# A change to a kernel

A Trainium2 kernel in Tile for eight cores. Each change is traced through the code before it is run; then its result is given, and at the end why.

## The inputs

From the reference program:

~~~python
kernel_name = 'mk_macaron_d1_jaxref_r2_626f07'
~~~

The reference program's inputs, by name, type and shape, before any split over the cores:

~~~text
L0_attn_x: bfloat16 [2, 2048, 1024]
L0_attn_w_attn: bfloat16 [3072, 1024]
L0_attn_w_o: bfloat16 [1024, 1024]
L0_ffn_in_gamma: bfloat16 [1024]
L0_ffn_in_beta: bfloat16 [1024]
L0_ffn_agg_w: bfloat16 [1024, 1024]
L0_ffn_agg_b: bfloat16 [1024]
L0_ffn_pn_gamma: bfloat16 [1024]
L0_ffn_pn_beta: bfloat16 [1024]
L0_ffn_d1_w: bfloat16 [1024, 4096]
L0_ffn_d1_b: bfloat16 [4096]
L0_ffn_d2_w: bfloat16 [4096, 1024]
L0_ffn_d2_b: bfloat16 [1024]
L0_ffn_bc_w: bfloat16 [1024, 1024]
L0_ffn_bc_b: bfloat16 [1024]
L0_ffn_gate_w: bfloat16 [1024, 1024]
L0_ffn_gate_b: bfloat16 [1024]
L0_ffn_out_gamma: bfloat16 [1024]
L0_ffn_out_beta: bfloat16 [1024]
~~~

## The kernel

This version passes the check below. Parts that the changes do not touch are left out, as marked.

~~~python
from concourse import mybir, bass, libnrt
from concourse.libnrt import PhysicalAddress
import concourse.replica_groups as rg
from concourse.masks import make_identity
bf = mybir.dt.bfloat16
f32 = mybir.dt.float32
i32 = mybir.dt.int32
AF = mybir.ActivationFunctionType
ALU = mybir.AluOpType
AX = mybir.AxisListType
G8 = [list(range(8))]
EIGHT = ("core_a", "core_b", "hbm")
D = 1024
DEP = mybir.DependencyInfo(mybir.DependencyClass.Sync, mybir.DependencyReason.DATA)
RM = 0.78125
MAGIC = 520671183.0
CA = 2.04186918
CC = 1.87373318
def input_shard_spec():
    return {
        "L0_attn_w_o": (("core_a", "core_b"), None),
        "L0_ffn_agg_w": (EIGHT, None),
        "L0_ffn_d1_w": (None, EIGHT),
        "L0_ffn_d1_b": (EIGHT,),
        "L0_ffn_d2_w": (EIGHT, None),
        "L0_ffn_bc_w": (None, EIGHT),
        "L0_ffn_bc_b": (EIGHT,),
    }
import json
REC = []
CUR = None
class Sim:
    SLOTS = {"mm": 6}
    LAT = {"p": 0.2, "a": 0.2, "v": 0.13, "g": 0.25}
    def __init__(self, t0):
        self.cur = {k: t0 for k in "pavg"}
        self.tok, self.q, self.tol = {}, {k: [] for k in "pavg"}, {"p": 0.1, "a": 0.05, "v": 0.04, "g": 0.3}
        self.allocs = {k: [] for k in self.SLOTS}
        self.freed = {}
        self.dma = t0 + 2.0
        self.now = t0
        self.cols, self.warm, self.by = {}, {}, {}
        self.kick = 1.6
        self.dummy, self.dname, self.D0, self.D1 = None, None, 24.0, 152.0
    def add(self, q, name, dur, deps, fn, takes=None, frees=None):
        self.q[q].append((name, dur, deps, fn, takes, frees))
        REC.append(["add", q, name, dur, list(deps), takes, str(frees) if frees else None])
    def rank(self, sinks):
        units = {u[0]: (q, u) for q in self.q for u in self.q[q]}
        succ = {}
        for nm, (q, u) in units.items():
            for d in u[2]:
                succ.setdefault({"AGA": "sendA", "AGC": "sendC"}.get(d, d), []).append(nm)
        memo = {}
        def r(nm):
            if nm not in memo:
                q, u = units[nm]
                memo[nm] = u[1] + max([sinks.get(nm, 0.0)] + [r(x) + (6.5 if nm[:4] == "send" else 0.0 if units[x][0] == q == "p" else self.LAT[q]) for x in succ.get(nm, [])])
            return memo[nm]
        boost = lambda q, u: 12.0 if u[5] or u[0][1:3] == "gb" else 8.0 if q == "p" and not u[4] else 0.0
        for q in self.q:
            self.q[q].sort(key=lambda u: -r(u[0]) - boost(q, u))
    def start(self, q, u):
        name, dur, deps, fn, takes, frees = u
        st = self.cur[q]
        for d in deps:
            if d not in self.tok:
                return None
            st = max(st, self.tok[d] - (0.2 if q == "p" and self.by.get(d) == "p" else 0.0))
        if takes:
            al = self.allocs[takes]
            if len(al) >= self.SLOTS[takes]:
                k = al[-self.SLOTS[takes]]
                if k not in self.freed:
                    return None
                st = max(st, self.freed[k])
        return st
    def clock(self, n):
        if n not in self.warm:
            busy = self.cols.get(n - 1, 0) >= 3060
            self.warm[n] = 0 if not busy else (1 if self.clock(n - 1) == 1.625 else 2)
        return (1.625, 0.8125, 1.0)[self.warm[n]]
    def dur(self, q, u, st):
        if q != "p" or u[1] < 0.2 or u[0].startswith("p") or u[0].startswith("fold"):
            return u[1]
        return u[1] * self.clock(int(st / 3.41333))
    def put(self, q, u, st):
        name, dur, deps, fn, takes, frees = u
        dur = self.dur(q, u, st)
        if q == "p" and u[1] >= 0.2:
            n = int((st + dur / 2) / 3.41333)
            self.cols[n] = self.cols.get(n, 0) + u[1] / 0.000513
        fn()
        self.now = max(self.now, st)
        self.cur[q] = st + dur
        self.tok[name] = st + dur + self.LAT[q]
        self.by[name] = q
        if takes:
            self.allocs[takes].append(name)
        if frees:
            self.freed[frees] = self.tok[name]
    def best(self, lim):
        top = None
        for q in "vapg":
            pick, held = None, 1e9
            for k, u in enumerate(self.q[q]):
                st = self.start(q, u)
                if st is None:
                    continue
                tol = self.tol[q]
                if q == "p" and self.clock(int(st / 3.41333)) > 1.5 and sum(v[1] for v in self.q["p"] if self.start(q, v) is not None) > 1.0:
                    tol = self.kick
                if st + self.dur(q, u, st) > min(lim.get(q, 1e9) + tol, held + (0.02 if q == "v" else 0.15)):
                    continue
                if pick is None or st < pick[0] - 0.01:
                    pick = (st, k)
                    held = min(held, st)
                if st <= self.cur[q] + 0.01:
                    break
            if pick and (top is None or pick[0] < top[0]):
                top = (pick[0], q, pick[1])
        return top
    def idle(self, top, until, lim):
        st = self.cur["p"]
        n = int(st / 3.41333)
        if not self.dummy or self.tok.get("ldg0", 1e9) > st or not self.D0 < st < self.D1 or (top and top[0] < st) or st >= until:
            return False
        d = 0.2627 * self.clock(n)
        nxt = [self.start("p", u) for u in self.q["p"]]
        if st + d > min([lim.get("p", 1e9)] + [a for a in nxt if a is not None]) - 0.05:
            return False
        al = self.allocs["mm"]
        if self.dname not in al[-self.SLOTS["mm"] :]:
            if len(al) >= self.SLOTS["mm"] and self.freed.get(al[-self.SLOTS["mm"]], 1e9) > st:
                return False
            self.dname = f"dummy{len(al)}"
            al.append(self.dname)
            self.dummy(True)
        self.dummy(False)
        self.cols[n] = self.cols.get(n, 0) + 512
        self.cur["p"] = self.freed[self.dname] = st + d
        return True
    def fill(self, until, lim):
        while True:
            b = self.best(lim)
            if self.idle(b, until, lim):
                continue
            if b is None or b[0] >= until:
                return
            st, q, k = b
            self.put(q, self.q[q].pop(k), st)
    def chain(self, items, ready):
        rec = [[e, dur, lat, [], bool(side)] for e, dur, lat, fn, side in items]
        REC.append(["chain", rec, ready])
        def wrap(k, f):
            def g():
                global CUR
                CUR = rec[k][3]
                b4 = set(self.tok)
                f()
                for kk in set(self.tok) - b4:
                    if kk not in [x[0] for x in CUR]:
                        CUR.append(["@" + kk, self.tok[kk] - self.now])
                CUR = None
            return g
        items = [(e, dur, lat, wrap(k, fn), side) for k, (e, dur, lat, fn, side) in enumerate(items)]
        for n, (e, dur, lat, fn, side) in enumerate(items):
            lim, t = {}, ready
            for e2, d2, l2, _, s2 in items[n : n + 60]:
                e2 = "g" if e2 == "x" else e2
                lim.setdefault(e2, t)
                if not s2:
                    t += d2 + l2
            st = max(ready, self.cur["g" if e == "x" else e])
            self.fill(st, lim)
            st = max(ready, self.cur["g" if e == "x" else e])
            self.now = max(self.now, st)
            if e == "x":
                b = max(st + 0.5, self.dma)
                self.dma = b + 0.2
                self.cur["g"] = st + 0.1
                fn()
                ready = b + 0.2 + 0.27
            else:
                fn()
                self.cur[e] = st + dur
                if not side:
                    ready = st + dur + lat
        return ready
    def load(self, name, mb):
        if CUR is None:
            REC.append(["load", name, mb])
        else:
            CUR.append([name, mb])
        self.dma = max(self.dma, self.now + 1.3) + mb * 3.15
        self.tok[name] = self.dma + 1.5
    def run(self, *names):
        while any((not names or u[0] in names) for q in self.q.values() for u in q):
            b = self.best({})
            if self.idle(b, 1e9, {}):
                continue
            assert b is not None, [(u[0], [d for d in u[2] if d not in self.tok]) for q in self.q.values() for u in q]
            st, q, k = b
            self.put(q, self.q[q].pop(k), st)
def _phys(logical, arm):
    return PhysicalAddress.from_phys(
        libnrt.logical_to_physical_core_id(logical, arm.node_id_4), node_id=arm.node_id_4
    )
def kernel(tc, ins, outs):
    nc = tc.nc
    out = outs[0].rearrange("b t d -> (b t) d")
    X = ins["L0_attn_x"]
    X2 = X.rearrange("b t d -> (b t) d")
    WA = ins["L0_attn_w_attn"]
    from contextlib import ExitStack
    with ExitStack() as es:
        sb = es.enter_context(tc.sbuf_pool(name="sb", bufs=1))
        wk = es.enter_context(tc.sbuf_pool(name="wk", bufs=2))
        sm = es.enter_context(tc.sbuf_pool(name="sm", bufs=6))
        pch = es.enter_context(tc.psum_pool(name="pch", bufs=2))
        pmm = es.enter_context(tc.psum_pool(name="pmm", bufs=6))
        V, S, T, GP = nc.vector, nc.scalar, nc.tensor, nc.gpsimd
        ET = mybir.EngineType
        es.enter_context(tc.manual_schedule(engines={ET.PE, ET.DVE, ET.Activation, ET.Pool}))
        sim = Sim(8.85)
        XL = sb.tile([32, 128], bf, name="XL")
        VR = sb.tile([36, 128], bf, name="VR")
        def vload(eng, dst, k, src, n=8):
            eng.dma_start(out=dst[8 * k : 8 * k + n, :], in_=src.rearrange("(c p) -> c p", p=128))
        vload(nc.sync, XL, 0, X[0, 2047, :])
        vload(nc.scalar, XL, 1, X[1, 2047, :])
        vload(nc.sync, XL, 2, ins["L0_ffn_in_gamma"])
        vload(nc.scalar, XL, 3, ins["L0_ffn_in_beta"])
        vload(nc.gpsimd, VR, 0, ins["L0_ffn_pn_gamma"])
        vload(nc.gpsimd, VR, 1, ins["L0_ffn_pn_beta"])
        vload(nc.scalar, VR, 2, ins["L0_ffn_agg_b"])
        vload(nc.gpsimd, VR, 3, ins["L0_ffn_d2_b"])
        vload(nc.scalar, VR, 4, ins["L0_ffn_d1_b"], 4)
        warm = sb.tile([1, 2], f32, name="warm")
        V.memset(warm[:], 0.0)
        S.activation(warm[:], warm[:], AF.Erf)
        aggw = sb.tile([128, D], bf, name="aggw")
        nc.sync.dma_start(out=aggw[:], in_=ins["L0_ffn_agg_w"][:])
        d1 = sb.tile([128, 8, 512], bf, name="d1")
        D1W = ins["L0_ffn_d1_w"].rearrange("(c p) n -> p c n", p=128)
        nc.sync.dma_start(out=d1[:, 0:4, :], in_=D1W[:, 0:4, :])
        nc.sync.dma_start(out=d1[:, 4:8, :], in_=D1W[:, 4:8, :])
        d2 = sb.tile([128, 4, D], bf, name="d2")
        D2W = ins["L0_ffn_d2_w"].rearrange("(c p) n -> p c n", p=128)
        nc.sync.dma_start(out=d2[:, 0:2, :], in_=D2W[:, 0:2, :])
        for nm, mb in (("vr", 0.15), ("aggw", 0.25), ("d1a", 0.5), ("d1b", 0.5), ("d2a", 0.5)):
            sim.load(nm, mb)
        x = [sb.tile([128, D], bf, name=f"x{i}") for i in range(4)]
        gw = sb.tile([128, 8, D], bf, name="gw")
        bcw = sb.tile([128, 8, 128], bf, name="bcw")
        wq = sb.tile([128, 8, 256], bf, name="wq")
        wkk = sb.tile([128, 8, 512], bf, name="wkk")
        wv = sb.tile([128, 8, 512], bf, name="wv")
        wo = sb.tile([128, 2, D], bf, name="wo")
        gb = sb.tile([1, D], bf, name="gb")
        bcb = sb.tile([1, 128], bf, name="bcb")
        ogr = sb.tile([1, 2, D], bf, name="ogr")
        WA3 = WA.rearrange("(s c p) n -> p s c n", s=3, p=128)
        GW3 = ins["L0_ffn_gate_w"].rearrange("(c p) n -> p c n", p=128)
        pid = nc.sync.partition_id()
        def ld(name, mb, after, out_, in_):
            d = nc.sync.dma_start(out=out_, in_=in_)
            tc.add_manual_dep(d.ins, after.ins.name, DEP, reason="queue the load behind the exchange")
            sim.load(name, mb)
        def ld_x(i, t):
            ld(f"ldx{t}", 0.25, i, x[t][:], X2[bass.ds(pid * 512 + 128 * t, 128), :])
        def ld_gw(i, q):
            ld(f"ldg{q}", 0.5, i, gw[:, 2 * q : 2 * q + 2, :], GW3[:, 2 * q : 2 * q + 2, :])
        def ld_rows(i):
            ld("ldr", 0.01, i, gb[:], ins["L0_ffn_gate_b"][:].unsqueeze(0))
            ld("ldr", 0.01, i, bcb[:], ins["L0_ffn_bc_b"][:].unsqueeze(0))
            ld("ldr", 0.01, i, ogr[:, 0, :], ins["L0_ffn_out_gamma"][:].unsqueeze(0))
            ld("ldr", 0.01, i, ogr[:, 1, :], ins["L0_ffn_out_beta"][:].unsqueeze(0))
        HOOK = {
            "a": lambda i: [ld_x(i, 3), ld("d2b", 0.5, i, d2[:, 2:4, :], D2W[:, 2:4, :]), ld_gw(i, 0), ld_gw(i, 1), ld_rows(i)],
            0: lambda i: [ld_gw(i, 2), ld_gw(i, 3), ld_x(i, 2), ld_x(i, 1)],
            1: lambda i: [
                ld("ldq", 0.5, i, wq[:], WA3[:, 0, :, bass.ds((pid // 2) * 256, 256)]),
                ld("ldk0", 0.5, i, wkk[:, 0:4, :], WA3[:, 1, 0:4, bass.ds((pid % 2) * 512, 512)]),
                ld("ldk1", 0.5, i, wkk[:, 4:8, :], WA3[:, 1, 4:8, bass.ds((pid % 2) * 512, 512)]),
            ],
            2: lambda i: [
                ld("ldb", 0.45, i, bcw[:], ins["L0_ffn_bc_w"].rearrange("(c p) n -> p c n", p=128)),
                ld("ldo", 0.5, i, wo[:], ins["L0_attn_w_o"].rearrange("(c p) n -> p c n", p=128)),
                ld("ldv0", 0.5, i, wv[:, 0:4, :], WA3[:, 2, 0:4, bass.ds((pid % 2) * 512, 512)]),
            ],
            3: lambda i: [ld("ldv1", 0.5, i, wv[:, 4:8, :], WA3[:, 2, 4:8, bass.ds((pid % 2) * 512, 512)]), ld_x(i, 0)],
        }
        ident = sb.tile([128, 128], bf, name="ident")
        make_identity(nc, ident[:])
        onesb = sb.tile([128, 128], bf, name="onesb")
        V.memset(onesb[:], RM / 1024)
        ones1 = sb.tile([1, 128], bf, name="ones1")
        V.memset(ones1[:], 1.0)
        e127 = ident[:, 127:128]
        M = sb.tile([128, 2, 128], bf, name="M")
        GP.memset(M[:], 1.0)
        GP.affine_select(
            out=M[:, 0, :], in_=M[:, 0, :], compare_op=ALU.is_ge, fill=0.0, base=0, pattern=[[1, 128]], channel_multiplier=-1
        )
        GP.affine_select(
            out=M[:, 1, :], in_=M[:, 1, :], compare_op=ALU.is_ge, fill=0.0, base=0, pattern=[[-1, 128]], channel_multiplier=1
        )
        FL = sb.tile([128, 8], f32, name="FL")
        V.memset(FL[:], 1.0)
        V.memset(FL[:, 0:1], 0.0)
        V.memset(FL[:, 4:5], 0.0)
        vpid = nc.vector.partition_id()
        fl = sb.tile([128, 1], f32, name="fl")
        V.tensor_copy(fl[:], FL[:, bass.ds(vpid, 1)])
        M0 = sb.tile([128, 128], bf, name="M0")
        def small(n, i, st, eps, deps):
            S1, S2 = SS[:, i, st, 0:2], SS[:, i, st, 2:4]
            t = {}
            r = R[n, i] = sb.tile([128, 2], f32, name=f"r{n}{i}")
            def new(k, w=1):
                t[k] = sm.tile([128, w], f32, name=f"s_{k}")
                return t[k][:]
            ops = [
                lambda: V.tensor_reduce(out=new("sm", 2), in_=SS[:, i, st, :].rearrange("p (a b) -> p a b", b=2), axis=AX.X, op=ALU.add),
                lambda: V.tensor_scalar(out=new("m"), in0=t["sm"][:, 0:1], scalar1=RM / 1024, scalar2=None, op0=ALU.mult),
                lambda: V.tensor_scalar(out=new("e"), in0=t["sm"][:, 1:2], scalar1=-RM * RM / 1024, scalar2=-RM * RM * eps, op0=ALU.mult, op1=ALU.add),
                lambda: V.scalar_tensor_tensor(out=new("v"), in0=t["m"][:], scalar=t["m"][:, 0:1], in1=t["e"][:], op0=ALU.mult, op1=ALU.add),
                lambda: V.tensor_scalar(out=new("y").bitcast(i32), in0=t["v"][:].bitcast(i32), scalar1=-0.5, scalar2=MAGIC, op0=ALU.mult, op1=ALU.add),
                lambda: V.scalar_tensor_tensor(out=new("w"), in0=t["y"][:], scalar=t["y"][:, 0:1], in1=t["v"][:], op0=ALU.mult, op1=ALU.mult),
                lambda: V.scalar_tensor_tensor(out=new("q"), in0=t["w"][:], scalar=CA, in1=t["w"][:], op0=ALU.add, op1=ALU.mult),
                lambda: V.scalar_tensor_tensor(out=r[:, 0:1], in0=t["q"][:], scalar=CC, in1=t["y"][:], op0=ALU.add, op1=ALU.mult),
                lambda: V.scalar_tensor_tensor(out=r[:, 1:2], in0=t["m"][:], scalar=-1.0 / RM, in1=r[:, 0:1], op0=ALU.mult, op1=ALU.mult),
            ]
            for k, f in enumerate(ops):
                nm = f"{n}m{i}" if k == len(ops) - 1 else f"{n}m{i}_{k}"
                sim.add("v", nm, 0.13 if k in (3, 5) else 0.07, deps if k == 0 else [f"{n}m{i}_{k - 1}"], f)
        def bn_small(n, i, src, eps, deps):
            t = {}
            r = R[n, i] = sb.tile([128, 2], f32, name=f"r{n}{i}")
            b6 = sb.tile([128, 2, 6], f32, name=f"bn{n}{i}")
            def new(k, w=1):
                t[k] = sm.tile([128, w], f32, name=f"x_{k}")
                return t[k][:]
            for k in range(2):
                sim.add("v", f"{n}b6{k}{i}", 0.61, [deps[k]], lambda k=k: V.bn_stats(out=b6[:, k, :], in_=src[:, 512 * k : 512 * k + 512]))
            ops = [
                lambda: V.bn_aggr(out=new("mv", 2), in_=b6[:]),
                lambda: V.tensor_scalar(out=new("v"), in0=t["mv"][:, 1:2], scalar1=-RM * RM, scalar2=-RM * RM * eps, op0=ALU.mult, op1=ALU.add),
                lambda: V.tensor_scalar(out=new("y").bitcast(i32), in0=t["v"][:].bitcast(i32), scalar1=-0.5, scalar2=MAGIC, op0=ALU.mult, op1=ALU.add),
                lambda: V.scalar_tensor_tensor(out=new("w"), in0=t["y"][:], scalar=t["y"][:, 0:1], in1=t["v"][:], op0=ALU.mult, op1=ALU.mult),
                lambda: V.scalar_tensor_tensor(out=new("q"), in0=t["w"][:], scalar=CA, in1=t["w"][:], op0=ALU.add, op1=ALU.mult),
                lambda: V.scalar_tensor_tensor(out=r[:, 0:1], in0=t["q"][:], scalar=CC, in1=t["y"][:], op0=ALU.add, op1=ALU.mult),
                lambda: V.scalar_tensor_tensor(out=r[:, 1:2], in0=t["mv"][:, 0:1], scalar=-1.0, in1=r[:, 0:1], op0=ALU.mult, op1=ALU.mult),
            ]
            for k, f in enumerate(ops):
                nm = f"{n}m{i}" if k == len(ops) - 1 else f"{n}m{i}_{k}"
                sim.add("v", nm, 0.13 if k in (0, 3) else 0.07, [f"{n}b60{i}", f"{n}b61{i}"] if k == 0 else [f"{n}m{i}_{k - 1}"], f)
        R, PS = {}, {}
        SS = sb.tile([128, 4, 4, 4], f32, name="SS")
        NWARM = 20
        wscr = sb.tile([128, 1], f32, name="wscr")
        junk = sb.tile([128, D], bf, name="junk")
        def normalize(dst, src, r):
            S.activation(dst, src, AF.Identity, bias=r[:, 1:2], scale=r[:, 0:1])
        def send(cc, k, src, dst, rearrange=False):
            if rearrange:
                inc = cc.remote_dma_broadcast_einops(dst, src, remote_sem=cc.sems[k], rearrange="R p S f -> S p R f")
            else:
                inc = cc.remote_dma_broadcast_einops(dst, src, remote_sem=cc.sems[k], repeat="R p f -> S p R f")
            cc.wait_inc(cc.sems[k], inc, acquire=[dst])
        def chain_tiles(ph):
            t = {"a": sb.tile([128, 9, 16], f32, name=f"Ga{ph}"), "b": sb.tile([128, 8, 128], bf, name=f"BC{ph}")}
            for k in range(4):
                t[k] = sb.tile([128, 9, 16], f32, name=f"G{ph}{k}")
            return t
        def touched(t):
            return [t["b"][:]] + [t[k][:, 0:8, :] for k in ("a", 0, 1, 2, 3)]
        def px_t():
            px = PS["px"] = pch.tile([128, 32], bf, name="pc")
            T.transpose(px[:], XL[:], ident[0:32, 0:32])
        def px_c():
            V.tensor_copy(XT[:], PS.pop("px")[:])
        VT = sb.tile([128, 36], f32, name="VT")
        XT = sb.tile([128, 32], f32, name="XT")
        ING, INB = XT[:, 16:24], XT[:, 24:32]
        PNG, PNB, AGB, D2B = [VT[:, 8 * k : 8 * k + 8] for k in range(4)]
        D1B = VT[:, 32:36]
        GO = sb.tile([128, 2], f32, name="GO")
        pgb = sb.tile([128, 8, 2], bf, name="pgb")
        d1s = sb.tile([128, 8, 512], bf, name="d1s")
        B1 = sb.tile([128, 4], f32, name="B1")
        G1n = sb.tile([128, 4], f32, name="G1n")
        def pv_t():
            pv = PS["pv"] = pch.tile([128, 36], bf, name="pc")
            T.transpose(pv[:], VR[:], ident[0:36, 0:36])
        def pv_c():
            V.tensor_copy(VT[:], PS.pop("pv")[:])
        def go():
            V.tensor_scalar(out=GO[:, 0:1], in0=ING[:, bass.ds(vpid, 1)], scalar1=(1.0 + 1e-6) ** -0.5, scalar2=None, op0=ALU.mult)
            V.tensor_copy(GO[:, 1:2], INB[:, bass.ds(vpid, 1)])
        def fold():
            pb = PS["pb"] = pmm.tile([128, 4, 2], f32, name="mm")
            for m in range(4):
                for c in range(8):
                    T.matmul(pb[:, m, :], d1[:, c, 128 * m : 128 * m + 128], pgb[:, c, :], start=c == 0, stop=c == 7)
        def fold_out():
            pb = PS.pop("pb")
            V.tensor_tensor(out=B1[:], in0=pb[:, :, 1], in1=D1B, op=ALU.add)
            V.tensor_scalar(out=G1n[:], in0=pb[:, :, 0], scalar1=-1.0 / RM, scalar2=None, op0=ALU.mult)
        sim.add("v", "pgb", 0.08, ["VT"], lambda: V.tensor_copy(pgb[:].rearrange("p c k -> p k c"), VT[:, 0:16].rearrange("p (k c) -> p k c", k=2)))
        for c in (0, 1, 2, 3, 4, 5, 6, 7):
            if c in (0, 4, 5):
                sim.add("a", f"ds{c}", 0.61, ["VT", "d1a" if c < 4 else "d1b"], lambda c=c: S.activation(d1s[:, c, :], d1[:, c, :], AF.Copy, scale=PNG[:, c : c + 1]))
            else:
                sim.add(
                    "v", f"ds{c}", 0.27, ["VT", "d1a" if c < 4 else "d1b"],
                    lambda c=c: V.tensor_scalar(out=d1s[:, c, :], in0=d1[:, c, :], scalar1=PNG[:, c : c + 1], scalar2=None, op0=ALU.mult),
                )
# ... lines 420 to 422 left out
        def col_bc(v):
            return v.unsqueeze(2).to_broadcast([128, 8, 2])
        def rs_cols(I, st, eps, mid=None):
            def new(k):
                st[k] = sm.tile([128, 2], f32, name=f"c_{k}")
                return st[k][:]
# ... lines 429 to 432 left out
            def var():
                new("v")
                for b in range(2):
                    m = ps()[:, b : b + 1]
                    V.scalar_tensor_tensor(out=st["v"][:, b : b + 1], in0=m, scalar=m, in1=st["e"][:, b : b + 1], op0=ALU.mult, op1=ALU.add)
# ... lines 438 to 447 left out
        def chain_items(cc, s0, CT_, ph, st, hook):
            items = []
            def I(e, dur, lat, fn, side=False):
                items.append((e, dur, lat, fn, side))
            def th_sq(n):
                TS = st["TS"]
                V.tensor_tensor(out=TS[:, :, 2:4], in0=TS[:, :, 0:2], in1=TS[:, :, 0:2], op=ALU.mult)
            def ts_x():
                TS = st["TS"] = sb.tile([128, 8, 4], bf, name=f"TSx{ph}")
                V.tensor_copy(TS[:, :, 0:2], st["xl"])
            def stats():
                ps = st["ps"] = pch.tile([128, 4], f32, name="pc")
                for c in range(8):
                    T.matmul(ps[:], onesb[:], st["TS"][:, c, :], start=c == 0, stop=c == 7)
# ... lines 462 to 466 left out
            def xg():
                t = st["xg"] = sm.tile([128, 2], f32, name="c_xg")
                V.scalar_tensor_tensor(
                    out=t[:], in0=st["ps"][:, 0:2], scalar=-1.0 / RM, in1=st["xl"][:, bass.ds(vpid, 1), :].squeeze(1), op0=ALU.mult, op1=ALU.add
                )
            rs_cols(I, st, 1e-11 / (1.0 + 1e-6))
# ... lines 473 to 477 left out
            def xn():
                t = st["xn"] = sm.tile([128, 2], bf, name="c_xn")
                for b in range(2):
                    V.scalar_tensor_tensor(
                        out=t[:, b : b + 1], in0=st["xg"][:, b : b + 1], scalar=st["r"][:, b : b + 1], in1=GO[:, 1:2], op0=ALU.mult, op1=ALU.add
                    )
# ... lines 484 to 488 left out
            def agg():
                pD = st["pD"] = pch.tile([128, 8, 2], f32, name="pc")
                for m in range(8):
                    i = T.matmul(pD[:, m, :], aggw[:, 128 * m : 128 * m + 128], st["xn"][:], start=True, stop=True)
                st["gate"] = i
            I("p", 0.25, 0.2, agg)
            agb = lambda: I("v", 0.1, 0.0, lambda: V.tensor_copy(CT_["a"][:, 8, :].rearrange("p (c b) -> p c b", b=2), col_bc(AGB)), True)
            def exchange(k, scale):
                def pd_f():
                    pd = st["pd"] = sb.tile([128, 16], f32, name=f"pd{ph}{k}")
                    V.tensor_scalar(out=pd[:], in0=st["pD"][:].rearrange("p c b -> p (c b)"), scalar1=scale, scalar2=None, op0=ALU.mult)
                I("v", 0.08, 0.0, pd_f)
                I("x", 0.0, 0.95, lambda: [send(cc, s0 + (0 if k == "a" else 1 + k), st["pd"][:], CT_[k][:, 0:8, :]), hook(k, st["gate"])])
                if k == "a":
                    agb()
                    if ph == 1:
                        I("v", 0.0, 0.0, lambda: sim.run("fold", *[f"ds{c}" for c in range(8)]), True)
                def red():
                    st["red"] = CT_[k][:].rearrange("p r (c b) -> p c b r", b=2)
                    TS = st["TS"] = sb.tile([128, 8, 4], bf, name=f"TS{ph}{k}")
                    with nc.allow_low_precision(reason="internal sum is float32; the result feeds a bf16 matmul"):
                        V.tensor_reduce(out=TS[:, :, 0:2], in_=st["red"], axis=AX.X, op=ALU.add)
                I("v", 0.22, 0.13, red)
            exchange("a", 1.0)
            for k in range(4):
                I("v", 0.08, 0.17, lambda: th_sq(k))
                I("p", 0.25, 0.22, stats)
                def P_mm():
                    pP = st["pP"] = pch.tile([128, 4, 2], f32, name="pc")
                    for m in range(4):
                        for c in range(8):
                            T.matmul(pP[:, m, :], d1s[:, c, 128 * m : 128 * m + 128], st["TS"][:, c, 0:2], start=c == 0, stop=c == 7)
                I("p", 0.85, 0.0, P_mm, True)
                def th_f(k=k):
                    th = st["th"] = sb.tile([128, 8, 2], f32, name=f"th{ph}{k}")
                    V.tensor_reduce(out=th[:], in_=st["red"], axis=AX.X, op=ALU.add)
                I("v", 0.22, 0.0, th_f, True)
                def mid(b):
                    if b == 0:
                        st["pc"] = sm.tile([128, 4, 2], f32, name="c_pc")
                    V.scalar_tensor_tensor(
                        out=st["pc"][:, :, b], in0=G1n[:], scalar=st["m"][:, b : b + 1], in1=st["pP"][:, :, b], op0=ALU.mult, op1=ALU.add
                    )
                rs_cols(I, st, 1e-6, mid)
                def hx_f():
                    st["hx"] = sm.tile([128, 4, 2], f32, name="c_hx")
                    for b in range(2):
                        V.scalar_tensor_tensor(
                            out=st["hx"][:, :, b], in0=st["pc"][:, :, b], scalar=st["r"][:, b : b + 1], in1=B1[:], op0=ALU.mult, op1=ALU.add
                        )
                I("v", 0.26, 0.14, hx_f)
                def erf_f():
                    st["er"] = sm.tile([128, 4, 2], f32, name="c_er")
                    S.activation(st["er"][:], st["hx"][:], AF.Erf, scale=0.7071067811865476)
                I("a", 0.1, 0.14, erf_f)
                def gg_f(k=k):
                    st["gg"] = sm.tile([128, 4, 2], bf, name="c_gg")
                    V.scalar_tensor_tensor(out=st["gg"][:], in0=st["er"][:], scalar=1.0, in1=st["hx"][:], op0=ALU.add, op1=ALU.mult)
                I("v", 0.08, 0.16, gg_f)
                def d2_mm():
                    pD = st["pD"] = pch.tile([128, 8, 2], f32, name="pc")
                    for m in range(8):
                        for c in range(4):
                            i = T.matmul(pD[:, m, :], d2[:, c, 128 * m : 128 * m + 128], st["gg"][:, c, :], start=c == 0, stop=c == 3)
                        if m == 7:
                            st["gate"] = i
# ... lines 555 to 562 left out
            def bc_mm():
                pB = st["pB"] = pch.tile([128, 2, 128], f32, name="pc")
                for b in range(2):
                    for c in range(8):
                        T.matmul(pB[:, b, :], st["TS"][:, c, b : b + 1].to_broadcast([128, 128]), bcw[:, c, :], start=c == 0, stop=False)
                    T.matmul(pB[:, b, :], ones1[:], bcb[:], start=False, stop=True)
            I("p", 1.2, 0.2, bc_mm)
            def bs():
                Bs = st["Bs"] = sb.tile([128, 8, 128], bf, name=f"Bs{ph}")
                V.tensor_copy(Bs[:, 0:4, :], st["pB"][:, 0:1, :].to_broadcast([128, 4, 128]))
            I("v", 0.6, 0.0, bs)
            I("a", 0.48, 0.0, lambda: S.copy(st["Bs"][:, 4:8, :], st["pB"][:, 1:2, :].to_broadcast([128, 4, 128])), True)
            I("x", 0.0, 1.5, lambda: send(cc, s0 + 5, st["Bs"][:], CT_["b"][:], rearrange=True))
            return items
        ORD = [3, 2, 1, 0]
        OG2 = sb.tile([128, D], bf, name="OG2")
        OB2 = sb.tile([128, D], bf, name="OB2")
        GBB = sb.tile([128, D], bf, name="GBB")
        h = [sb.tile([128, D], bf, name=f"h{i}") for i in range(4)]
        hT = [sb.tile([128, 8, 128], bf, name=f"hT{i}") for i in range(4)]
        g = [sb.tile([128, D], bf, name=f"g{i}") for i in range(4)]
        xp = [sb.tile([128, D], bf, name=f"xp{i}") for i in range(4)]
        As = sb.tile([128, 2, 512], bf, name="As")
        Cs = sb.tile([128, 4, 256], bf, name="Cs")
        woT = sb.tile([128, 8, 256], bf, name="woT")
        AG = sb.tile([128, 8, 1024], bf, name="AG")
        CG = sb.tile([128, 8, 1024], bf, name="CG")
        h1h = sb.tile([128, D], bf, name="h1h")
        h1hT = sb.tile([128, 8, 128], bf, name="h1hT")
        t1, t2 = chain_tiles(1), chain_tiles(2)
        GL = sb.tile([128, 8, 8], f32, name="GL")
        BCv = lambda t: t["b"][:].rearrange("p r f -> p (r f)")
        HS = [slice(0, 512), slice(512, 1024)]
        def pe(name, alloc, mms, per, dur, deps, kind="mm"):
            n = len(mms) // per
            key = f"{name}_0" if n > 1 else name
            for k in range(n):
                def fn(k=k):
                    if k == 0 and alloc:
                        alloc()
                    for m in mms[per * k : per * k + per]:
                        m()
                nm = name if k == n - 1 else f"{name}_{k}"
                sim.add("p", nm, dur, deps if k == 0 else [f"{name}_{k - 1}"], fn, takes=kind if k == 0 else None)
            return key
        def alloc(key, shape, dt=f32):
            def f():
                PS[key] = pmm.tile(shape, dt, name="mm")
            return f
        def transpose(name, src, deps, dst):
            key = ("t", name)
            k = pe(
                name, alloc(key, [128, 8, 128], bf),
                [lambda c=c: T.transpose(PS[key][:, c, :], src[:, 128 * c : 128 * c + 128], ident[:]) for c in range(8)], 8, 0.55, deps,
            )
            sim.add("a", name + "c", 0.91, [name], lambda: S.copy(dst, PS.pop(key)[:]), frees=k)
        def mm(o, l, r, first, last):
            T.matmul(o, l, r, start=first, stop=last)
        PE_BIAS = (0, 1)
        def gate(pre, i, deps):
            transpose(f"{pre}tr{i}", h[i], deps, hT[i][:])
            for hh in range(2):
                key = (pre, i, hh)
# ... lines 626 to 629 left out
                    def bias(hh=hh, key=key):
                        alloc(key, [128, 512])()
                        mm(PS[key][:], ones1[:], gb[:, HS[hh]], True, False)
# ... lines 633 to 640 left out
        def squares(src, i, st):
            S.activation(junk[:], src, AF.Square, accum_out=SS[:, i, st, 2:3])
        def acc(out_, in0, in1, s):
            V.scalar_tensor_tensor(out=out_, in0=in0, scalar=1.0, in1=in1, op0=ALU.mult, op1=ALU.add, accum_out=s)
        def normed(n, i, dst, src):
            r = R[n, i]
            S.activation(dst, src, AF.Identity, bias=r[:, 1:2], scale=r[:, 0:1])
        ENDS = (0, 1)
        BN = {("z", 0)}
# ... lines 650 to 680 left out
        yl = sb.tile([128, 8], f32, name="yl")
        def A_blk(c, dm):
            r = 2 * (c // 2) + (dm // 4)
            o = (c % 2) * 512 + (dm % 4) * 128
            return AG[:, r, o : o + 128]
        def C_row(c, oq):
            r = 2 * oq + (c // 4)
            o = (c % 4) * 256
            return CG[:, r, o : o + 256]
        def last_token():
            def py():
                p = PS["py"] = pch.tile([128, 8], f32, name="pc")
                for o in range(8):
                    mm(p[:, o : o + 1], xp[3][:, 128 * o : 128 * o + 128], e127, True, True)
            sim.add("p", "py", 0.25, ["xd03", "xd13"], py)
            sim.add("v", "yl", 0.1, ["py"], lambda: V.tensor_copy(yl[:], PS.pop("py")[:]))
        def ffn1_end(i):
            finalize("o", i, "BC1", t1, False)
            sim.add("a", f"hq{i}", 1.04, [f"ox0{i}", f"ox1{i}"], lambda: squares(xp[i][:], i, 2))
            small("h", i, 2, 1e-5, [f"hq{i}"])
            sim.add("a", f"hn{i}", 1.13, [f"hm{i}"], lambda: normed("h", i, h[i][:], xp[i][:]))
            transpose(f"htr{i}", h[i], [f"hn{i}"], hT[i][:])
        KT = lambda w: (hT[w] if w >= 0 else h1hT)
        KN = lambda w: (h[w] if w >= 0 else h1h)
        W = {w: {} for w in range(4)}
        def put(w, nm, shape):
            W[w][nm] = wk.tile(shape, bf, name=nm)
        def att_a(w):
            for q in range(2):
                key = ("a", w, q)
                mms = [
                    lambda dd=dd, c=c, q=q: mm(PS["a", w, q][:, dd, :], A_blk(c, 4 * q + dd), hT[w][:, c, :], c == 0, c == 7)
                    for dd in range(4) for c in range(8)
                ]
                k = pe(f"ta{q}{w}", alloc(key, [128, 4, 128]), mms, 8, 0.53, ["AGA", f"htr{w}c"] + ([f"sb{w + 2}"] if w < 2 else []))
                sim.add("a", f"tc{q}{w}", 0.5, [f"ta{q}{w}"] + ([f"tc0{w}"] if q else []),
                        lambda q=q, key=key: [put(w, "tT", [128, 8, 128]) if q == 0 else None, S.copy(W[w]["tT"][:, 4 * q : 4 * q + 4, :], PS.pop(key)[:])], frees=k)
# ... lines 718 to 724 left out
            def P0():
                put(w, "P", [128, 2, 128])
                V.scalar_tensor_tensor(out=W[w]["P"][:, 0, :], in0=PS[key][:, 0, :], scalar=0.0, in1=M[:, 0, :], op0=ALU.max, op1=ALU.mult)
            def P1():
                V.scalar_tensor_tensor(
                    out=W[w]["P"][:, 1, :], in0=PS.pop(key)[:, 1, :], scalar=0.0, in1=(M[:, 1, :] if w > 0 else M0[:]), op0=ALU.max, op1=ALU.mult
                )
# ... lines 732 to 734 left out
        def att_c(w):
            for q in range(2):
                key = ("c", w, q)
                mms = [
                    lambda dd=dd, k=k, q=q: mm(
                        PS["c", w, q][:, dd, :], KN(w - k)[:, 128 * (4 * q + dd) : 128 * (4 * q + dd) + 128], W[w]["P"][:, k, :], k == 0, k == 1
                    )
                    for dd in range(4) for k in range(2)
                ]
                k = pe(f"uc{q}{w}", alloc(key, [128, 4, 128]), mms, 8, 0.53, [f"pp{w}"] + ([f"yd0{w + 2}", f"yd1{w + 2}"] if w < 2 else []))
                sim.add("a", f"ut{q}{w}", 0.5, [f"uc{q}{w}"] + ([f"ut0{w}"] if q else []),
                        lambda q=q, key=key: [put(w, "UT", [128, 8, 128]) if q == 0 else None, S.copy(W[w]["UT"][:, 4 * q : 4 * q + 4, :], PS.pop(key)[:])], frees=k)
# ... lines 747 to 754 left out
                def xd(q=q, key=key):
                    o, y = xp[w][:, HS[q]], PS.pop(key)[:].rearrange("p a n -> p (a n)")
                    if ("y", w) in BN:
                        V.tensor_tensor(out=o, in0=y, in1=o, op=ALU.add)
                    else:
                        acc(o, y, o, SS[:, w, 3, q : q + 1])
# ... lines 761 to 783 left out
        def input_tile(i):
            bn_small("x", i, x[i], 1e-5, [f"ldx{i}"] * 2)
            sim.add("a", f"xn{i}", 1.13, [f"xm{i}"], lambda: normed("x", i, h[i][:], x[i][:]))
            sim.add("g", f"xp{i}", 2.1, [f"ldx{i}", "ogc10", "ogc11"], lambda: GP.tensor_tensor(out=xp[i][:], in0=x[i][:], in1=OB2[:], op=ALU.add))
            gate("1", i, [f"xn{i}"])
        input_tile(3)
        for m in range(2):
            key = ("A", m)
            k = pe(f"A{m}", alloc(key, [128, 512]),
                   [lambda c=c, m=m: mm(PS["A", m][:], wq[:, c, 128 * m : 128 * m + 128], wkk[:, c, :], c == 0, c == 7) for c in range(8)],
                   2, 0.53, ["ldq", "ldk0", "ldk1"])
            sim.add("a", f"Ac{m}", 0.5, [f"A{m}"], lambda m=m: S.mul(As[:, m, :], PS.pop(("A", m))[:], 1.0 / 128), frees=k)
        input_tile(2)
        for oc in range(2):
            transpose(f"wo{oc}", wo[:, oc, :], ["ldo"], woT[:, :, 128 * oc : 128 * oc + 128])
        for m in range(2):
            key = ("C", m)
            mms = [
                lambda c=c, q=q, m=m: mm(PS["C", m][:, q, :], wv[:, c, 128 * (2 * m + q) : 128 * (2 * m + q) + 128], woT[:, c, :], c == 0, c == 7)
                for q in range(2) for c in range(8)
            ]
            k = pe(f"C{m}", alloc(key, [128, 2, 256]), mms, 4, 0.53, ["wo0c", "wo1c", "ldv0", "ldv1"])
            sim.add("a", f"Cc{m}", 0.5, [f"C{m}"], lambda m=m: S.copy(Cs[:, 2 * m : 2 * m + 2, :], PS.pop(("C", m))[:]), frees=k)
        input_tile(1)
        input_tile(0)
        ffn1_end(1)
        ffn1_end(0)
        STAGE = {"a": att_a, "b": att_b, "c": att_c, "d": att_d, "z": lambda w: finalize("z", w, "BC2", t2, True), "g": lambda w: gate("2", w, [f"yn{w}"] + ([f"sb{w + 1}"] if w < 3 else []))}
        for s_ in "a2 b2 c2 d2 g3 z3 a1 b1 c1 d1 g2 z2 a0 t0 b0 c0 d0 g1 z1 g0 z0".split():
            if s_ == "t0":
                transpose("hhtr", h1h, ["halo"], h1hT[:])
            else:
                STAGE[s_[0]](int(s_[1]))
        def warm_mm(k):
            if k == 0:
                PS["warm"] = pmm.tile([128, 512], f32, name="mm")
            T.matmul(PS["warm"][:], d1[:, k % 8, 0:128], d1[:, k % 8, :], start=True, stop=True)
        for k in range(NWARM):
            sim.add("p", f"wu{k}", 0.53 / 2, ["fold"] if k == 0 else [f"wu{k - 1}"], lambda k=k: warm_mm(k), takes="mm" if k == 0 else None)
        sim.add("v", "wuend", 0.07, [f"wu{NWARM - 1}"], lambda: V.tensor_copy(wscr[:], PS.pop("warm")[:, 0:1]), frees="wu0")
        def dummy(first):
            if first:
                PS["dummy"] = pmm.tile([128, 512], f32, name="mm")
            else:
                T.matmul(PS["dummy"][:], gw[:, 0, 0:128], gw[:, 0, 0:512], start=True, stop=True)
        sim.dummy = dummy
        SINKS = {"yl": 75.0, "sendA": 6.5, "sendC": 6.5}
        SINKS.update({f"zx{hh}{w}": 16.0 + 5.8 * (w + 1) + 4.0 * (w > 1) for w in ORD for hh in range(2)})
        SINKS.update({f"ds{c}": 100.0 for c in range(8)})
        SINKS["fold"] = 100.0
        SINKS.update({"wo0c": 110.0, "wo1c": 110.0})
        V.memset(SS[:], 0.0)
        with tc.collective(replica_groups=G8, shared_outs=touched(t1) + [AG[:], CG[:]], sems=8) as cc:
            def ag(nm, k, src, dst):
                send(cc, k, src, dst)
                sim.dma = max(sim.dma, sim.now + 0.5) + 5.85
                sim.tok[nm] = sim.dma + 0.5
            sim.add("g", "sendA", 0.1, ["bcs", "Ac0", "Ac1"], lambda: ag("AGA", 6, As[:].rearrange("p a n -> p (a n)"), AG[:]))
            sim.add("g", "sendC", 0.1, ["bcs", "sendA", "Cc0", "Cc1"], lambda: ag("AGC", 7, Cs[:].rearrange("p a n -> p (a n)"), CG[:]))
            st = {"xl": XT[:, 0:16].rearrange("p (b c) -> p c b", b=2)}
            items = [("p", 0.07, 0.2, px_t, False), ("v", 0.1, 0.13, px_c, False)]
            items += chain_items(cc, 0, t1, 1, st, lambda k, i: HOOK[k](i))
            sim.tol.update(p=0.5)
            sim.rank(SINKS)
            t = sim.chain(items, 11.4)
            sim.tok["bcs"] = sim.now + 0.2
            sim.tok["BC1"] = t
            sim.run("yl")
        with tc.collective(replica_groups=G8, shared_outs=touched(t2) + [GL[:], h1h[:]], sems=8) as cc:
            send(cc, 0, yl[:], GL[:])
            for arm in tc.SwitchCoreId([ET.Pool], n=128):
                r = arm.logical % 8
                tgt = _phys(arm.logical - r + (r + 1) % 8, arm)
                m = rg.get_dma_mask_from_physical(arm.pa.phys, tgt.phys)
                src = _phys(arm.logical - r + (r + 7) % 8, arm)
                mi = rg.get_dma_mask_from_physical(src.phys, arm.pa.phys)
                cc.remote_dma(h1h[:], h[3][:], remote_sem=cc.sems[7], pid=tgt.pnc, routing_id=tgt.rid, dma_engine_mask=m)
                cc.wait_inc(cc.sems[7], bin(mi).count("1"), acquire=[h1h[:]])
            t = sim.now
            sim.tok["halo"] = t + 4.0
            xl2 = sb.tile([128, 8, 2], f32, name="xl2")
            st = {"xl": xl2[:]}
            items = [("v", 0.1, 0.13, lambda: V.tensor_copy(xl2[:].rearrange("p c b -> p b c"), GL[:, 3:8:4, :]), False)]
            items += chain_items(cc, 1, t2, 2, st, lambda k, i: None)
            sim.tol.update(p=0.6, v=0.1, a=0.1)
            sim.tok["BC2"] = sim.chain(items, t + 1.3)
        flat = lambda t: t[:].rearrange("p a b -> p (a b)")
        PARTS = {
            3: [(d1, 0, 4), (wkk, 4, 4)],
            2: [(wv, 0, 4), (d1s, 4, 4)],
            1: [(d2, 0, 4), (wo, 4, 2), (wq, 6, 2)],
            0: [(woT, 1, 2), (As, 3, 1), (Cs, 4, 1), (bcw, 5, 1), (t1["b"], 6, 1), (aggw, 7, 1)],
        }
        def part(t, n):
            return (t[:] if len(t.shape) == 2 else flat(t)).rearrange("p (r d) -> p r d", r=n)
        def slot(w, r):
            for t, r0, n in PARTS[w]:
                if r0 <= r < r0 + n:
                    return part(t, n)[:, r - r0, :]
        bufs = {w: [part(t, n) for t, r0, n in PARTS[w]] for w in ORD}
        HW = [(slice(0, 512), ("zx0",)), (slice(512, 1024), ("zx1",))]
        PIECES = [(w, c, d) for w in ORD for c, d in HW]
        o4 = out.rearrange("(r t p) d -> t p r d", r=8, t=4)
        with tc.collective(replica_groups=G8, shared_outs=[b for w in ORD for b in bufs[w]], sems=8) as cc:
            def gather(w, k, c):
                sem = cc.sems[k]
                for arm in tc.SwitchCoreId([ET.Pool], n=128):
                    r = arm.logical % 8
                    tgt = _phys(arm.logical - r, arm)
                    if r:
                        m = rg.get_dma_mask_from_physical(arm.pa.phys, tgt.phys)
                        cc.remote_dma(slot(w, r)[:, c], x[w][:, c], remote_sem=sem, pid=tgt.pnc, routing_id=tgt.rid, dma_engine_mask=m)
                    else:
                        if k == 0:
                            cc.wait_entry_barrier(synchronizes=[b for k in ORD for b in bufs[k]])
                        tot = sum(bin(rg.get_dma_mask_from_physical(_phys(arm.logical + k, arm).phys, arm.pa.phys)).count("1") for k in range(1, 8))
                        cc.wait_inc(sem, tot, acquire=[b[:, :, c] for b in bufs[w]])
            prev = []
            for k, (w, c, deps) in enumerate(PIECES):
                sim.add("g", f"gather{k}", 0.2, [f"{d}{w}" for d in deps] + prev, lambda w=w, k=k, c=c: gather(w, k, c))
                prev = [f"gather{k}"]
            sim.run()
            REC.append(["sinks", SINKS])
            print("JSONREC", json.dumps(REC))
            print("TOKREC", json.dumps({k: v for k, v in sim.tok.items()}))
        for arm in tc.SwitchCoreId([ET.SP], n=128):
            if arm.logical % 8 == 0:
                for w, c, _ in PIECES:
                    nc.sync.dma_start(out=o4[w, :, 0, c], in_=x[w][:, c])
                    for t, r0, n in PARTS[w]:
                        k = 1 if r0 == 0 else 0
                        nc.sync.dma_start(out=o4[w, :, r0 + k : r0 + n, c], in_=part(t, n)[:, k:n, c])
~~~

## The check

Each version is built for the chip and then run in the instruction-level simulator with its race detector on. The run must end, and the outputs must be finite and agree with the reference within bounds. A version can fail by a data race, a semaphore race, a deadlock, NaN or inf, wrong values, a read of memory that it has not written, or a refusal by the build. The simulator fills memory that was never written with NaN and refuses most reads of bytes that still belong to an earlier tile. Tile gives a tile its slot at its first write; tiles of one tag take their slots in the order in which the code first writes them, while other ready work may be reordered; a deadlock over slots is found when the kernel is built.

## Change 1, to the kernel above

~~~diff
--- before.py
+++ after.py
@@ -41,7 +41,7 @@
         self.now = t0
         self.cols, self.warm, self.by = {}, {}, {}
         self.kick = 1.6
-        self.dummy, self.dname, self.D0, self.D1 = None, None, 24.0, 152.0
+        self.dummy, self.dname, self.D0, self.D1 = None, None, 30.0, 152.0
     def add(self, q, name, dur, deps, fn, takes=None, frees=None):
         self.q[q].append((name, dur, deps, fn, takes, frees))
         REC.append(["add", q, name, dur, list(deps), takes, str(frees) if frees else None])
@@ -282,14 +282,14 @@
             1: lambda i: [
                 ld("ldq", 0.5, i, wq[:], WA3[:, 0, :, bass.ds((pid // 2) * 256, 256)]),
                 ld("ldk0", 0.5, i, wkk[:, 0:4, :], WA3[:, 1, 0:4, bass.ds((pid % 2) * 512, 512)]),
-                ld("ldk1", 0.5, i, wkk[:, 4:8, :], WA3[:, 1, 4:8, bass.ds((pid % 2) * 512, 512)]),
+                ld("ldk1", 0.5, i, wkk[:, 4:8, :], WA3[:, 1, 4:8, bass.ds((pid % 2) * 512, 512)]), ld_x(i, 0),
             ],
             2: lambda i: [
                 ld("ldb", 0.45, i, bcw[:], ins["L0_ffn_bc_w"].rearrange("(c p) n -> p c n", p=128)),
                 ld("ldo", 0.5, i, wo[:], ins["L0_attn_w_o"].rearrange("(c p) n -> p c n", p=128)),
                 ld("ldv0", 0.5, i, wv[:, 0:4, :], WA3[:, 2, 0:4, bass.ds((pid % 2) * 512, 512)]),
             ],
-            3: lambda i: [ld("ldv1", 0.5, i, wv[:, 4:8, :], WA3[:, 2, 4:8, bass.ds((pid % 2) * 512, 512)]), ld_x(i, 0)],
+            3: lambda i: [ld("ldv1", 0.5, i, wv[:, 4:8, :], WA3[:, 2, 4:8, bass.ds((pid % 2) * 512, 512)])],
         }
         ident = sb.tile([128, 128], bf, name="ident")
         make_identity(nc, ident[:])
@@ -867,12 +867,13 @@
             items += chain_items(cc, 1, t2, 2, st, lambda k, i: None)
             sim.tol.update(p=0.6, v=0.1, a=0.1)
             sim.tok["BC2"] = sim.chain(items, t + 1.3)
+        sim.run("ta00", "ta10")
         flat = lambda t: t[:].rearrange("p a b -> p (a b)")
         PARTS = {
             3: [(d1, 0, 4), (wkk, 4, 4)],
             2: [(wv, 0, 4), (d1s, 4, 4)],
             1: [(d2, 0, 4), (wo, 4, 2), (wq, 6, 2)],
-            0: [(woT, 1, 2), (As, 3, 1), (Cs, 4, 1), (bcw, 5, 1), (t1["b"], 6, 1), (aggw, 7, 1)],
+            0: [(AG, 0, 8)],
         }
         def part(t, n):
             return (t[:] if len(t.shape) == 2 else flat(t)).rearrange("p (r d) -> p r d", r=n)
@@ -882,25 +883,26 @@
                     return part(t, n)[:, r - r0, :]
         bufs = {w: [part(t, n) for t, r0, n in PARTS[w]] for w in ORD}
         HW = [(slice(0, 512), ("zx0",)), (slice(512, 1024), ("zx1",))]
-        PIECES = [(w, c, d) for w in ORD for c, d in HW]
+        ALL = slice(0, 128)
+        PIECES = [(w, p, c, d) for w in ORD for c, d in HW for p in ([ALL] if w else [slice(0, 64), slice(64, 128)])]
         o4 = out.rearrange("(r t p) d -> t p r d", r=8, t=4)
-        with tc.collective(replica_groups=G8, shared_outs=[b for w in ORD for b in bufs[w]], sems=8) as cc:
-            def gather(w, k, c):
+        with tc.collective(replica_groups=G8, shared_outs=[b for w in ORD for b in bufs[w]], sems=10) as cc:
+            def gather(w, k, p, c):
                 sem = cc.sems[k]
                 for arm in tc.SwitchCoreId([ET.Pool], n=128):
                     r = arm.logical % 8
                     tgt = _phys(arm.logical - r, arm)
                     if r:
                         m = rg.get_dma_mask_from_physical(arm.pa.phys, tgt.phys)
-                        cc.remote_dma(slot(w, r)[:, c], x[w][:, c], remote_sem=sem, pid=tgt.pnc, routing_id=tgt.rid, dma_engine_mask=m)
+                        cc.remote_dma(slot(w, r)[p, c], x[w][p, c], remote_sem=sem, pid=tgt.pnc, routing_id=tgt.rid, dma_engine_mask=m)
                     else:
                         if k == 0:
                             cc.wait_entry_barrier(synchronizes=[b for k in ORD for b in bufs[k]])
                         tot = sum(bin(rg.get_dma_mask_from_physical(_phys(arm.logical + k, arm).phys, arm.pa.phys)).count("1") for k in range(1, 8))
-                        cc.wait_inc(sem, tot, acquire=[b[:, :, c] for b in bufs[w]])
+                        cc.wait_inc(sem, tot, acquire=[b[p, :, c] for b in bufs[w]])
             prev = []
-            for k, (w, c, deps) in enumerate(PIECES):
-                sim.add("g", f"gather{k}", 0.2, [f"{d}{w}" for d in deps] + prev, lambda w=w, k=k, c=c: gather(w, k, c))
+            for k, (w, p, c, deps) in enumerate(PIECES):
+                sim.add("g", f"gather{k}", 0.2, [f"{d}{w}" for d in deps] + (prev or ["ta10"]), lambda w=w, k=k, p=p, c=c: gather(w, k, p, c))
                 prev = [f"gather{k}"]
             sim.run()
             REC.append(["sinks", SINKS])
@@ -908,8 +910,8 @@
             print("TOKREC", json.dumps({k: v for k, v in sim.tok.items()}))
         for arm in tc.SwitchCoreId([ET.SP], n=128):
             if arm.logical % 8 == 0:
-                for w, c, _ in PIECES:
-                    nc.sync.dma_start(out=o4[w, :, 0, c], in_=x[w][:, c])
+                for w, p, c, _ in PIECES:
+                    nc.sync.dma_start(out=o4[w, p, 0, c], in_=x[w][p, c])
                     for t, r0, n in PARTS[w]:
                         k = 1 if r0 == 0 else 0
-                        nc.sync.dma_start(out=o4[w, :, r0 + k : r0 + n, c], in_=part(t, n)[:, k:n, c])
+                        nc.sync.dma_start(out=o4[w, p, r0 + k : r0 + n, c], in_=part(t, n)[p, k:n, c])
~~~

### Trace

1. Hunks in the diff's order.
 - `Sim.__init__`: `D0` goes from 24.0 to 30.0, the model time at which filler matmuls may begin (tag `mm` in `pmm`).
 - HOOK 1 and 3: `ld_x(i, 0)`, which writes `x[0]` by a DMA on the sync queue, moves from hook 3 to hook 1.
 - New `sim.run("ta00", "ta10")` between the second chain and the third collective.
 - `PARTS[0]`: six buffers replaced by `(AG, 0, 8)`.
 - `PIECES`: four-tuples; w=0 split into partitions 0-63 and 64-127.
 - Third collective: `sems=10`; `gather` takes `p`; slices `[p, c]` and `b[p, :, c]`; gather 0 also depends on `ta10`.
 - Output DMAs slice partitions by `p`.

2. `D0`. `idle` returns False unless `self.D0 < st < self.D1`, so fillers between 24 and 30 vanish. Filler reads `gw[:, 0, 0:512]`; is it loaded? `self.tok.get("ldg0", 1e9) > st` makes `idle` return False until `ld_gw(i, 0)` has been traced, so the write precedes the read in the trace. Filler PSUM slots are entered in `allocs["mm"]` and `freed`, and a new one is taken only when the sixth-last entry is freed. Fewer fillers ask for fewer slots, and nothing evacuates a filler's result.

3. The moved load. `ld` issues `nc.sync.dma_start(out=x[0][:], ...)` with a manual dependency on `st["gate"]` of exchange 1 rather than 3. Does anything use `x[0]` between the two points? `x` tiles have their own names in `sb`, and the readers `bn_small("x", 0, ...)` and `xp0` depend on `ldx0`, a token that `sim.load` sets. In hook 1 the gate is the last `d2_mm` matmul, already issued. The token moves earlier and the write moves with it. The loads in hooks 2 and 3 queue a little later; their consumers carry tracked dependencies. Closed.

4. Does `sim.run("ta00", "ta10")` name real units? `att_a(w)` names `f"ta{q}{w}"`; for w=0 these are `ta00` and `ta10`. `pe` has 32 matmuls at 8 each, so n=4: `ta00_0`, `ta00_1`, `ta00_2`, and the last part bears the plain name `ta00`. The loop `any((not names or u[0] in names) ...)` therefore goes on until the last part of both is placed. Dependencies are `AGA`, `htr0c`, `sb2`. `AGA` comes from `sendA`, which `last_token`'s path (`ta*3`, then `xd03`, `xd13`, `yl`) already forced in the first collective. `htr0c` hangs on `ffn1_end(0)`, whose units are queued. `BC2` and `halo` tokens are set too. The printed dependencies form no circle; `sb2` is in att_b, which is partly left out.

5. `AG` is now a landing buffer on core r=0. Who reads it? Of its old contents, only `A_blk`, used in `att_a` for w=3,2,1,0; `C_row` uses `CG`. A peer's write must follow every one of these reads.
 - w=3: `sim.run("yl")` already traced them.
 - w=0: the new run traces them.
 - w=2: `ta00` needs `sb2`. Its definition lies in att_b, left out, but the name and the `tT` ring of two point to the consumer of `tT` for w=2, after `ta02` and `ta12`.
 - w=1: `ta01` and `ta11` depend on `AGA`, `htr1c`, `sb3`; nothing in `ta00`'s list names them. Could they stay behind, to be traced inside the third collective?

6. Following w=1. The PE queue is sorted by `-r - boost`. The sinks are `16.0 + 5.8 * (w + 1)`: 27.6 for w=1, 21.8 for w=0, with the same stage string a, b, c, d, g, z behind both. Moreover gate 0 waits on `sb1` (`[f"sb{w + 1}"]`), which adds to the rank of w=1's att_a. `_0` parts have `takes` and get no boost, so `ta01_0` and `ta11_0` sort ahead of `ta00_0`. Their inputs also come earlier: `ldx1` is in hook 0, `ldx0` in hook 1, and `sb3` precedes `sb2` by the same reasoning. `best` stops at the first unit with `st <= cur + 0.01`, so a ready w=1 `_0` part wins over a w=0 `_0` part; once `ta01_0` is placed, its later parts carry the 8.0 boost. `tc11` is not a reader of `AG`. The order rests on the model's priorities instead of a dependency edge, so a small doubt remains, though these priorities point the same way.

7. Is the traced read also finished before peers write? All ten gathers run inside the third `tc.collective`, whose `shared_outs` now include `AG`, and root calls `cc.wait_entry_barrier(synchronizes=...)` over all `bufs`. PE reads are issued asynchronously, so trace order alone proves nothing; the entry handshake has to wait for tracked accesses. The same list holds `d1s`, read by PE in `P_mm` of chain 2, hence PE reads are the kind of access that handshake covers. Could waiting for `ta10` block Pool in a circle? `ta10` needs no halo and no later Pool unit: `xp0`, `sendA` and the like, if needed, are placed ahead of it by tokens.

8. Old contents of `AG`: the first collective's arrivals are received by `cc.wait_inc(..., acquire=[dst])` in `send` before any `ta`. No stale arrival of sem 6 can land on new data, since the `ta` reads follow that full count.

9. Gather indices. 2+2+2+4 = 10 pieces, k=0..9, and `cc.sems` has 10; the last index, 9, fits. First trip k=0: w=3, p=0:128, c=0:512. Middle k=6: w=0, p=0:64, c=0:512. Last k=9: w=0, p=64:128, c=512:1024. Each has its own semaphore, and `tot` sums mask bits over seven peers, independent of `p`. Is the inner `for k in range(1, 8)` clobbering `k`? It lives in a generator, as does the barrier's list comprehension. Does 64 partitions alter the increment count? The mask is explicit, and `tot` sums mask bits.

10. Coverage. `part(AG, 8)` is [128, 8, 1024]; `slot(0, r)` returns row r, r=1..7. Output: r0=0 gives k=1, rows 1..7 from `AG`; row 0 from `x[0][p, c]`, after `zx00` or `zx10`. `acquire` `b[p, :, c]` includes the unwritten row 0, whose older bytes are not output. The four (p, c) blocks tile the row exactly. Partition starts 0 and 64 with 1024-byte runs are ordinary DMA operands.

11. The buffers dropped from `PARTS[0]` (`woT`, `As`, `Cs`, `bcw`, `t1["b"]`, `aggw`) keep their earlier uses and merely stop receiving. Tile allocation is unchanged: `AG` existed already.

12. Weighing. No certain fault turned up. The riskiest new access is the peers' write into root's `AG`, closed by `sim.run("ta00", "ta10")` before the collective together with its entry barrier; the residue is w=1's order, resting on ranks. Left out: parts of att_b, finalize, gate. The forecast is that the version passes; should it fail, a data race on `AG` is likeliest.

Verdict before the run: it passes the check (chance of passing: 80 in 100).

### Result

The version passed the check.

## Why change 1 passed

A near version failed with a data race:

~~~text
concourse.bass_interp.WorkerRaceCondition: Worker process crashed during simulation: 1 (exit code 1)
Worker 1 raised bass_rust.RaceCondition: Multi-core race on AG_201: prior op issued by core 0, current op issued by core 5 (detected on core 0)
WRITE(AG_201) without proper synchronization with prior op READ(AG_201) which is core 0 PE instruction #2705, but this WRITE is only synchronized with core 0 PE instructions through #2696.
Prior Instruction I-6723 :  PE Ldweights in=[dt.bfloat16@AG_201_set+5376:[[8192, 128], [1, 128]]] tile_size=(128, 128) tile_position=(0, 0)  layer=timed_kernel
[cut]
~~~

From that version to this one:

~~~diff
--- before.py
+++ after.py
@@ -868,4 +868,5 @@
             sim.tol.update(p=0.6, v=0.1, a=0.1)
             sim.tok["BC2"] = sim.chain(items, t + 1.3)
+        sim.run("ta00", "ta10")
         flat = lambda t: t[:].rearrange("p a b -> p (a b)")
         PARTS = {
~~~

The easiest break was `(AG, 0, 8)` in `PARTS[0]`: peers now push output rows into core 0's `AG`, which its own PE still reads through `A_blk` in `att_a`. `sim.run("ta00", "ta10")` traces the w=0 reads before `with tc.collective(...)` opens.

The near version lacks only that line. It already had the gather dependency `(prev or ["ta10"])`, so tracing the read ahead of core 0's first gather unit did not suffice. With the line absent, the last `ta` parts could be traced inside the collective. The message says core 5's WRITE is "only synchronized with core 0 PE instructions through #2696", while the read is #2705. The rule, taken from the message and the one-line difference, is that peers' sends are ordered after the receiver's accesses to the `shared_outs` buffers traced before entering the collective, and a read traced after entry is uncovered here.

The message names the buffer and an Ldweights but no unit. Read as elements, offset 5376 is 5·1024+256: r=5, o=256, hence c=4, dm=6, which is q=1 and dd=2: the third of four parts, `ta10_2` if w=0, and row 5 is the one that core 5 writes. PE reads for w=3, 2 and 1 show no fault in the passing run.

On a chip. No chip run of this version is shown, and a pass in the simulator leaves that open.

The trace in hindsight. The forecast was right. Step 7 decided it, with steps 4 and 5: "trace order alone proves nothing", and the new run puts the w=0 reads ahead of the collective's entry. Step 7 inferred that the entry handshake covers earlier PE reads; the near version's message supports that, since it shows coverage stopping at #2696. The pass settles step 6's doubt about w=1 for this schedule, which rested on model ranks, and the index and increment questions of step 9. Steps 4, 5 and 6 leaned on `sb2` and `sb3`, whose definitions in att_b are left out. Whether some other rank order would leave `ta01` or `ta11` behind is not run.

To carry over. When a buffer that an engine still reads becomes a remote landing zone, check that every local read is traced before the receiving core enters the collective, unless the peers wait for something that it sends after the read; a dependency on the receiver's own first unit inside it does not order the peers' writes when, as here, that unit sends them nothing.
